# A change to a kernel

A Trainium2 kernel in Tile for eight cores. Each change is traced through the code before it is run; then its result is given, and at the end why.

## The inputs

From the reference program:

~~~python
kernel_name = 'mk_flamingo_gated_d2_seqx_r8_06e8e5'
~~~

The reference program's inputs, by name, type and shape, before any split over the cores:

~~~text
x: bfloat16 [32, 128, 128]
ctx_1024: bfloat16 [32, 128, 128]
g_xattn: bfloat16 [2]
g_ffn: bfloat16 [2]
L0_xattn_Wq: bfloat16 [128, 128]
L0_xattn_bq: bfloat16 [128]
L0_xattn_Wk: bfloat16 [128, 128]
L0_xattn_bk: bfloat16 [128]
L0_xattn_Wv: bfloat16 [128, 128]
L0_xattn_bv: bfloat16 [128]
L0_xattn_Wo: bfloat16 [128, 128]
L0_xattn_bo: bfloat16 [128]
L0_ffn_Wg: bfloat16 [128, 8]
L0_ffn_W1: bfloat16 [8, 128, 256]
L0_ffn_W2: bfloat16 [8, 256, 128]
L1_xattn_Wq: bfloat16 [128, 128]
L1_xattn_Wkv: bfloat16 [128, 256]
L1_ffn_gate_w: bfloat16 [8, 128]
L1_ffn_w1: bfloat16 [8, 128, 512]
L1_ffn_b1: bfloat16 [8, 512]
L1_ffn_w2: bfloat16 [8, 512, 128]
L1_ffn_b2: bfloat16 [8, 128]
~~~

## The kernel

This version passes the check below.

~~~python
import numpy as np
import ml_dtypes
import concourse.bass as bass
import concourse.tile as tile
from concourse import mybir
from concourse.kernels.custom_comms.mesh import (
    tile_mesh_allgather_device,
    tile_mesh_alltoall_device,
)
BF = mybir.dt.bfloat16
F16 = mybir.dt.float16
F32 = mybir.dt.float32
I32 = mybir.dt.int32
U32 = mybir.dt.uint32
ACT = mybir.ActivationFunctionType
ALU = mybir.AluOpType
AX = mybir.AxisListType
NB = 4
P = 128
H = 16
E = 8
CAP = 512
KEY_SHIFT = 10
STEPS = (61200, 3600, 212, 13, 1, 0)
NS = len(STEPS) - 1
SAFE = 60.0
EXP_SET = "natural_log_exp_and_others"
USE_IF = True
IF_ENGINES = (mybir.EngineType.PE, mybir.EngineType.DVE, mybir.EngineType.Activation)
Y0_DVE = (3, 4, 5)
DG_POOL = (3, 6)
SPLIT = 2
TOK_GROUPS = ((0, 2), (2, 4))
GROUPS = [list(range(8))]
def input_shard_spec():
    return {"x": (("core_a", "core_b", "hbm"), None, None),
            "ctx_1024": (("core_a", "core_b", "hbm"), None, None)}
def _consts():
    p = np.arange(P)
    a = {"ident": np.eye(P)}
    b = {"cent": np.eye(P) - 1.0 / P,
         "mask16": (p[:, None] // 8 == np.arange(16)[None, :])}
    q = p % 64
    hs = np.zeros((P, 8))
    for h in range(8):
        hs[:, h] = (q < 32) & (p // 64 * 4 + q // 8 == h)
    b["hsel"] = hs
    f = {"ident32": np.eye(P)}
    m = np.zeros((P, 4))
    for j in range(4):
        m[:, j] = np.where(q < 32, q // 8 == j, (q < 36) & (q - 32 == j))
    f["mask"] = m
    f["ksel"] = ((q >= 32) * 1.0)[:, None]
    w = (p // 8 + 1.0)[:, None]
    f["thr0"] = w * STEPS[0]
    f["dw"] = np.concatenate([w * (STEPS[i + 1] - STEPS[i]) for i in range(NS)], 1)
    f["pre0"] = w * STEPS[1]
    f["steps"] = np.concatenate([np.full((P, 17), STEPS[i]) for i in range(NS)], 1)
    def pack(d, dt):
        off, cols, o = {}, [], 0
        for k, v in d.items():
            v = np.asarray(v, np.float64)
            off[k] = (o, o + v.shape[1])
            o += v.shape[1]
            cols.append(v)
        return np.ascontiguousarray(np.concatenate(cols, 1).astype(dt)), off
    return pack(a, ml_dtypes.bfloat16), pack(b, ml_dtypes.bfloat16), pack(f, np.float32)
def kernel(tc, ins, outs):
    nc = tc.nc
    out = outs[0]
    consts = []
    for n, (arr, off) in enumerate(_consts()):
        consts.append((nc.inline_tensor(arr, name=f"const{n}"), list(arr.shape), off))
    from contextlib import ExitStack
    st = ExitStack()
    with st:
        cp = st.enter_context(tc.sbuf_pool(name="cp", bufs=1))
        st.enter_context(tc.manual_schedule(engines={mybir.EngineType.Activation, mybir.EngineType.PE, mybir.EngineType.DVE, mybir.EngineType.Pool}))
        wk = st.enter_context(tc.sbuf_pool(name="wk", bufs=2))
        ps_s = st.enter_context(tc.psum_pool(name="ps_s", bufs=2))
        ps_a = st.enter_context(tc.psum_pool(name="ps_a", bufs=4))
        def T(shape, dt, name):
            return cp.tile(shape, dt, name=name)
        def W(shape, dt, name, bufs=2):
            return wk.tile(shape, dt, name=name, bufs=bufs)
        def PS(shape, dt, name):
            return ps_a.tile(shape, dt, name=name, tag="a")
        def BS(b):
            return slice(b * P, (b + 1) * P)
        ct = [T(s, F32 if i == 2 else BF, f"ct{i}") for i, (_, s, _) in enumerate(consts)]
        def C(i, k):
            o = consts[i][2][k]
            return ct[i][:, o[0]:o[1]]
        x_sb = T([P, NB, P], BF, "x_sb")
        ctx_sb = T([P, NB, P], BF, "ctx_sb")
        w4 = T([P, 4, P], BF, "w4")
        names4 = ("L0_xattn_Wq", "L0_xattn_Wk", "L0_xattn_Wv", "L0_xattn_Wo")
        brow = T([1, 2, 2, 2, 64], BF, "brow")
        nc.vector.memset(brow[:, 0], 0.0)
        nc.vector.memset(brow[:, 1], 1.0)
        wq0p = T([P, 2, 2, 64], BF, "wq0p")
        wk0p = T([P, 2, 2, 64], BF, "wk0p")
        wq1p = T([P, 2, 2, 64], BF, "wq1p")
        wk1p = T([P, 2, 2, 64], BF, "wk1p")
        for t in (wq0p, wk0p, wq1p, wk1p):
            nc.gpsimd.memset(t[:], 0.0)
        nc.sync.dma_start(out=x_sb[:], in_=ins["x"][:, :, :].rearrange("b p d -> p b d"))
        nc.scalar.dma_start(out=ctx_sb[:], in_=ins["ctx_1024"][:, :, :].rearrange("b p d -> p b d"))
        nc.scalar.dma_start(out=ct[0][:], in_=consts[0][0][:, :])
        nc.scalar.preload_act_table_set(EXP_SET)
        nc.sync.dma_start(out=w4[:, 1, :], in_=ins[names4[1]][:, :])
        nc.sync.dma_start(out=w4[:, 0, :], in_=ins[names4[0]][:, :])
        nc.sync.dma_start(out=ct[2][:], in_=consts[2][0][:, :])
        for i, k in ((1, "L0_xattn_bk"), (0, "L0_xattn_bq")):
            nc.sync.dma_start(out=brow[:, i].rearrange("o a s r -> o (a s) r")[:, :, 0:32],
                              in_=ins[k][:].rearrange("(o a r) -> o a r", o=1, a=4))
        nc.sync.dma_start(out=w4[:, 2, :], in_=ins[names4[2]][:, :])
        nc.sync.dma_start(out=w4[:, 3, :], in_=ins[names4[3]][:, :])
        nc.sync.dma_start(out=ct[1][:], in_=consts[1][0][:, :])
        g4 = T([P, 4], BF, "g4")
        nc.sync.dma_start(out=g4[:, 0:2], in_=ins["g_xattn"][:].rearrange("(o d) -> o d", o=1).broadcast_to([P, 2]))
        nc.sync.dma_start(out=g4[:, 2:4], in_=ins["g_ffn"][:].rearrange("(o d) -> o d", o=1).broadcast_to([P, 2]))
        bvo = T([P, 2], BF, "bvo")
        nc.sync.dma_start(out=bvo[:, 0:1], in_=ins["L0_xattn_bv"][:].rearrange("(p o) -> p o", o=1))
        nc.sync.dma_start(out=bvo[:, 1:2], in_=ins["L0_xattn_bo"][:].rearrange("(p o) -> p o", o=1))
        bo_r = T([1, P], BF, "bo_r")
        nc.sync.dma_start(out=bo_r[:], in_=ins["L0_xattn_bo"][:].rearrange("(o d) -> o d", o=1))
        wg0 = T([P, E], BF, "wg0")
        nc.sync.dma_start(out=wg0[:], in_=ins["L0_ffn_Wg"][:, :])
        w1_0 = T([P, E, 256], BF, "w1_0")
        nc.sync.dma_start(out=w1_0[:], in_=ins["L0_ffn_W1"][:, :, :].rearrange("e d f -> d e f"))
        w2_0 = T([P, E, 2, P], BF, "w2_0")
        nc.sync.dma_start(out=w2_0[:], in_=ins["L0_ffn_W2"][:, :, :].rearrange("e (p c) d -> p e c d", c=2))
        wq1 = T([P, P], BF, "wq1")
        nc.sync.dma_start(out=wq1[:], in_=ins["L1_xattn_Wq"][:, :])
        wkv1 = T([P, 2 * P], BF, "wkv1")
        nc.sync.dma_start(out=wkv1[:], in_=ins["L1_xattn_Wkv"][:, :])
        gw_sb = T([E, P], BF, "gw_sb")
        nc.sync.dma_start(out=gw_sb[:], in_=ins["L1_ffn_gate_w"][:, :])
        b2_sb = T([E, P], BF, "b2_sb")
        nc.sync.dma_start(out=b2_sb[:], in_=ins["L1_ffn_b2"][:, :])
        w1_1 = T([P, E, 512], BF, "w1_1")
        nc.sync.dma_start(out=w1_1[:], in_=ins["L1_ffn_w1"][:, :, :].rearrange("e d f -> d e f"))
        w1_r = T([P, E, 512], BF, "w1_r")
        nc.sync.dma_start(out=w1_r[:], in_=ins["L1_ffn_w1"][:, P - 1:P, :].rearrange("e d f -> d e f").broadcast_to([P, E, 512]))
        w2_1 = T([P, E, 4, P], BF, "w2_1")
        nc.sync.dma_start(out=w2_1[:], in_=ins["L1_ffn_w2"][:, :, :].rearrange("e (p c) d -> p e c d", c=4))
        ident = C(0, "ident")
        ident32 = C(2, "ident32")
        ones_r = T([1, P], BF, "ones_r")
        nc.vector.memset(ones_r[:], 1.0)
        mhalf = T([P, NB, 1], F32, "mhalf")
        nc.gpsimd.memset(mhalf[:], -0.5)
        eps = T([P, 1], F32, "eps")
        nc.vector.memset(eps[:], 1e-5)
        eidx = T([P, NB, E], U32, "eidx")
        for e in range(E):
            nc.gpsimd.memset(eidx[:, :, e:e + 1], E - 1 - e)
        ident8 = T([P, P, E], BF, "ident8")
        nc.gpsimd.tensor_copy(ident8[:], ident.unsqueeze(2).to_broadcast([P, P, E]))
        mex = T([P, 2, P], BF, "mex")
        nc.gpsimd.memset(mex[:], 0.0)
        xn_d = T([P, NB, P], BF, "xn_d")
        nc.gpsimd.memset(xn_d[:, :, P - 1:P], 1.0)
        class LN:
            def __init__(self, xs, name, raw=None):
                self.xs, self.raw, self.name = xs, raw, name
                self.mv = T([P, NB, 2], F32, "mv" + name)
                self.rstd = T([P, NB, 1], F32, "rstd" + name)
                self.xt = T([P, NB, P], BF, "xt" + name)
                self.xns, self.pl, self.st, self.nm, self.nb = {}, {}, {}, {}, {}
                if raw is not None:
                    self.pr = T([P, NB, E], F32, "pr" + name)
                    self.ex = T([P, NB, E], F32, "ex" + name)
            def stats_only(self, b):
                stt = W([P, 6], F32, "stt", bufs=4)
                nc.vector.bn_stats(stt[:], self.xs[:, b, :])
                nc.vector.bn_aggr(self.mv[:, b, :], stt[:])
            def bn(self, b):
                self.st[b] = W([P, 6], F32, "stt", bufs=4)
                nc.vector.bn_stats(self.st[b][:], self.xs[:, b, :])
            def aggr(self, b):
                nc.vector.bn_aggr(self.mv[:, b, :], self.st[b][:])
            def stats(self, bs):
                for b in bs:
                    self.bn(b)
                for b in bs:
                    self.aggr(b)
            def rstds(self, r, act=False):
                if not act:
                    nc.gpsimd.tensor_scalar(self.rstd[:, r], self.mv[:, r, 1:2], 1e-5, None, ALU.add)
                    nc.gpsimd.tensor_tensor(self.rstd[:, r], self.rstd[:, r], mhalf[:, r], ALU.pow)
                    return
                nc.scalar.activation(self.rstd[:, r], self.mv[:, r, 1:2], ACT.Ln, bias=eps[:, 0:1])
                nc.scalar.activation(self.rstd[:, r], self.rstd[:, r], ACT.Exp, scale=-0.5)
            def negmax(self, r, pl):
                self.pl[r.start] = pl
                nm = W([P, r.stop - r.start, 1], F32, "nm")
                self.nm[r.start] = nm
                nc.vector.tensor_reduce(nm[:], pl, axis=AX.X, op=ALU.max, negate=True)
            def nbias(self, r):
                nb = W([P, r.stop - r.start, 1], F32, "nb")
                self.nb[r.start] = nb
                nc.vector.tensor_tensor(nb[:], self.nm[r.start][:], self.rstd[:, r], ALU.mult)
            def softmax_a(self, r):
                for b in range(r.start, r.stop):
                    i = b - r.start
                    nc.scalar.activation(self.ex[:, b], self.pl[r.start][:, i], ACT.Exp, bias=self.nb[r.start][:, i], scale=self.rstd[:, b])
            def softmax_b(self, r):
                n = r.stop - r.start
                ex = self.ex[:, r]
                rs = W([P, n, 1], F32, "rs")
                nc.vector.tensor_reduce(rs[:], ex, axis=AX.X, op=ALU.add)
                yield
                nc.vector.reciprocal(rs[:], rs[:])
                yield
                nc.vector.tensor_tensor(self.pr[:, r], ex, rs[:].to_broadcast([P, n, E]), ALU.mult)
            def xn(self, b):
                self.xns[b] = W([P, P], BF, "xn", bufs=4)
                nc.vector.tensor_scalar(self.xns[b][:], self.xs[:, b, :], self.mv[:, b, 0:1], self.rstd[:, b, :], ALU.subtract, ALU.mult)
            def xn_t(self, b, pt):
                nc.tensor.transpose(pt, self.xns[b][:], ident)
        def kproj(wkp, bias, hf, kb, dve=False):
            pk = PS([P, 512], F32, "pk")
            nc.tensor.matmul(pk[:], lhsT=wkp[:, hf].rearrange("p s r -> p (s r)"), rhs=ctxT[:], start=True, stop=True)
            if dve:
                nc.vector.tensor_scalar(kb[:, hf, :], pk[:], bias, None, ALU.add)
            else:
                nc.scalar.activation(kb[:, hf, :], pk[:], ACT.Identity, bias=bias)
        def kmask(kt, hf, kb, js=range(4)):
            for j in js:
                nc.vector.tensor_scalar(kt[:, hf, j, :], kb[:, hf, :], C(2, "mask")[:, j:j + 1], None, ALU.mult)
        def vproj(wv, v):
            pv = PS([P, NB, P], F32, "pv")
            for b in range(NB):
                nc.tensor.matmul(pv[:, b, :], lhsT=ctxT[:, BS(b)], rhs=wv, start=True, stop=True)
            return lambda: nc.vector.tensor_copy(v[:].rearrange("p b h e -> p (b h) e")[:, :, 0:8], pv[:].rearrange("p b (h e) -> p (b h) e", e=8))
        vs = [T([P, NB, H, 9], BF, f"v{i}") for i in range(2)]
        for v in vs:
            nc.gpsimd.memset(v[:, :, :, 8:9], 1.0)
        sqs = {}
        def square(src, name):
            sqs[name] = W([P, 2, 512], BF, "sq")
            for hf in range(2):
                nc.gpsimd.tensor_tensor(sqs[name][:, hf], src[:, hf], src[:, hf], ALU.mult)
        def square_b(src, name, b0, b1):
            if name not in sqs:
                sqs[name] = W([P, 2, 512], BF, "sq")
            c = slice(b0 * P, b1 * P)
            nc.gpsimd.tensor_tensor(sqs[name][:, :, c], src[:, :, c], src[:, :, c], ALU.mult)
        def sqmax_a(name, pn, now=True):
            sq = sqs[name]
            for hf in range(2):
                for b in range(NB):
                    nc.tensor.matmul(pn[:, hf * NB + b, :], lhsT=sq[:, hf, BS(b)], rhs=C(1, "hsel"), start=True, stop=True)
            mm = T([P, 1], F32, "sqm" + name)
            def rest():
                nc.vector.tensor_reduce(mm[:], pn.rearrange("p a h -> p (a h)"), axis=AX.X, op=ALU.max)
                return mm
            return rest() if now else rest
        def sqmax_b(mm, name, pm, now=True):
            nc.tensor.transpose(pm, mm[:], ident32)
            mx = T([1, 1], F32, "sqx" + name)
            def rest():
                nc.vector.tensor_reduce(mx[:], pm, axis=AX.X, op=ALU.max)
                return mx
            return rest() if now else rest
        class Attn:
            def __init__(self, ln, wqp, bq, kt, v, scale, name, split=False):
                self.split = split
                self.ln, self.wqp, self.bq, self.kt, self.v, self.scale = ln, wqp, bq, kt, v, scale
                self.qt = T([P, 2, 512], BF, "qt" + name)
                self.flag = T([1, 1], I32, "flag" + name)
                self.name = name
                self.sT, self.pT, self.bankA, self.o, self.banks = {}, {}, {}, {}, {}
            def q(self, b, pq):
                for hf in range(2):
                    nc.tensor.matmul(pq[:, hf, :], lhsT=self.wqp[:, hf].rearrange("p s r -> p (s r)"), rhs=self.ln.xt[:, b, :], start=True, stop=True)
                nc.scalar.activation(self.qt[:, :, BS(b)], pq, ACT.Copy)
            def q_all(self, hf, dve=False):
                pq = PS([P, 512], F32, "pqa")
                nc.tensor.matmul(pq[:], lhsT=self.wqp[:, hf].rearrange("p s r -> p (s r)"), rhs=self.ln.xt[:].rearrange("p b t -> p (b t)"), start=True, stop=True)
                if dve:
                    nc.vector.tensor_scalar(self.qt[:, hf, :], pq[:], self.bq[:, hf:hf + 1], None, ALU.add)
                else:
                    nc.scalar.activation(self.qt[:, hf, :], pq[:], ACT.Identity, bias=self.bq[:, hf:hf + 1])
            def check(self, qmx, kmx):
                ok = W([1, 1], F32, "ok")
                nc.vector.tensor_tensor(ok[:], qmx[:], kmx[:], ALU.mult)
                nc.vector.tensor_scalar(self.flag[:], ok[:], (SAFE / self.scale) ** 2, None, ALU.is_gt)
            def unit(self, u):
                return (u // 2, u % 2) if self.split else (u // 4 * 2 + u % 2, u // 2 % 2)
            def redo(self, b, reuse=True):
                qt, kt = self.qt, self.kt
                if True:
                    for hf in range(2):
                        sm = ps_s.tile([P, 2, 4, P], F32, name="sm", tag="s")
                        for s in range(2):
                            rs = slice(64 * s, 64 * s + 32)
                            nc.tensor.matmul(sm[:, s], lhsT=qt[rs, hf, BS(b)], rhs=kt[rs, hf, :, BS(b)], start=True, stop=True)
                        nc.vector.tensor_reduce(mex[:, hf].rearrange("p (s r) -> p s r", s=2)[:, :, 32:36], sm[:], axis=AX.X, op=ALU.max, negate=True)
                    pm = ps_s.tile([P, 2, P], BF, name="pm", tag="s")
                    for hf in range(2):
                        nc.tensor.transpose(pm[:, hf, :], mex[:, hf, :], ident)
                    for s in range(2):
                        nc.vector.tensor_copy(qt[64 * s + 32:64 * s + 36, :, BS(b)], pm[64 * s + 32:64 * s + 36, :, :])
                for u in (v for v in range(8) if self.unit(v)[0] == b):
                    self.S(u)
                    self.exp(u)
                    self.av(u, reuse)
            def S(self, u):
                b, hf = self.unit(u)
                sT = ps_s.tile([P, 2, 4, P], F32, name="sT", tag="s")
                self.sT[u] = sT
                for j in range(4):
                    for s in range(2):
                        rs = slice(64 * s, 64 * s + 64)
                        nc.tensor.matmul(sT[:, s, j, :], lhsT=self.kt[rs, hf, j, BS(b)], rhs=self.qt[rs, hf, BS(b)], start=True, stop=True)
            def exp(self, u):
                pT = W([P, 8, P], BF, "pT", bufs=4)
                self.pT[u] = pT
                nc.scalar.activation(pT[:], self.sT[u][:].rearrange("p s j q -> p (s j) q"), ACT.Exp, scale=self.scale)
            def av(self, u, reuse=False):
                b, hf = self.unit(u)
                if not reuse and (u % 4 == 0 or (self.split and u == 6)):
                    self.alloc(b)
                po = self.po(b)
                for h in range(8):
                    nc.tensor.matmul(po[:, hf * 8 + h, :], lhsT=self.pT[u][:, h, :], rhs=self.v[:, b, hf * 8 + h, :], start=True, stop=True)
            def alloc(self, b):
                self.bankA[b // 2] = self.banks[b] = PS([P, 512], F32, "bankA")
                if not self.split or b == 0:
                    self.banks[b + 1] = self.banks[b]
            def po(self, b):
                i = 0 if self.split and b >= 2 else b % 2
                return self.banks[b][:, 144 * i:144 * i + 144].rearrange("p (h e) -> p h e", e=9)
            def norm(self, g):
                po = self.bankA[g][:, 0:288].rearrange("p (h e) -> p h e", e=9)
                rc = W([P, 2 * H, 1], F32, "rc")
                nc.vector.reciprocal(rc[:], po[:, :, 8:9])
                o = W([P, 2 * H, 8], BF if self.name == "0" else F32, "o" + self.name)
                nc.vector.tensor_tensor(o[:], po[:, :, 0:8], rc[:].to_broadcast([P, 2 * H, 8]), ALU.mult)
                self.o[g] = o[:].rearrange("p (b h) e -> p b (h e)", b=2)
            def norm1(self, b):
                po = self.po(b)
                rc = W([P, H, 1], F32, "rc1")
                nc.vector.reciprocal(rc[:], po[:, :, 8:9])
                o = W([P, H, 8], F32, "o1b")
                nc.vector.tensor_tensor(o[:], po[:, :, 0:8], rc[:].to_broadcast([P, H, 8]), ALU.mult)
                return o[:].rearrange("p h e -> p (h e)")
        def tiebroken(pr, name):
            k = T([P, NB, E], F32, "tb" + name)
            nc.vector.tensor_scalar(k[:].bitcast(U32), pr[:].bitcast(U32), 0xFFFFFFF8, None, ALU.bitwise_and)
            nc.vector.tensor_tensor(k[:].bitcast(U32), k[:].bitcast(U32), eidx[:], ALU.bitwise_or)
            return k
        lnA = LN(x_sb, "a")
        lnA.stats(range(NB))
        lnA.rstds(slice(0, NB), True)
        pc = PS([P, NB, P], BF, "ptc")
        for b in range(NB):
            nc.tensor.transpose(pc[:, b, :], ctx_sb[:, b, :], ident)
        ctxT = T([P, 512], BF, "ctxT")
        nc.scalar.activation(ctxT[:], pc[:].rearrange("p b k -> p (b k)"), ACT.Copy)
        pw = PS([P, 4, P], BF, "ptw")
        for i in (1, 0):
            nc.tensor.transpose(pw[:, i, :], w4[:, i, :], ident)
            nc.vector.tensor_copy((wq0p, wk0p)[i][:, :, :, 0:32], pw[:, i, :].rearrange("p (a s r) -> p a s r", a=2, s=2))
        pbc = PS([P, 4], F32, "pbc")
        for i in range(4):
            nc.tensor.matmul(pbc[:, i:i + 1], lhsT=brow[:, i // 2, i % 2].rearrange("o s r -> o (s r)"), rhs=ones_r[:, 0:1], start=True, stop=True)
        bcol = T([P, 4], F32, "bcol")
        nc.vector.tensor_copy(bcol[:], pbc[:])
        kb0 = T([P, 2, 512], BF, "kb0")
        kt0 = T([P, 2, 4, 512], BF, "kt0")
        kproj(wk0p, bcol[:, 2:3], 0, kb0)
        pnx = PS([P, NB, P], BF, "pnx")
        for b in range(NB):
            lnA.xn(b)
            nc.tensor.transpose(pnx[:, b, :], lnA.xns[b][:], ident)
        kmask(kt0, 0, kb0)
        nc.scalar.activation(lnA.xt[:], pnx[:], ACT.Copy)
        at0 = Attn(lnA, wq0p, bcol[:, 0:2], kt0, vs[0], 8 ** -0.5, "0")
        at0.q_all(0)
        kproj(wk0p, bcol[:, 3:4], 1, kb0, dve=True)
        at0.S(0)
        at0.q_all(1, dve=True)
        at0.S(1)
        for i in (2, 3):
            nc.tensor.transpose(pw[:, i, :], w4[:, i, :], ident)
        kmask(kt0, 1, kb0)
        wom = T([P, 144], BF, "wom")
        wv0 = T([P, P], BF, "wv0")
        nc.vector.tensor_copy(wv0[:], pw[:, 2, :])
        wv0t, wo0t = wv0[:], wom[:, 0:128]
        bo2 = T([1, 144], BF, "bo2")
        tg = T([P, 4], F32, "tg")
        x1 = T([P, NB, P], F32, "x1")
        lnB = LN(x1, "b", raw=True)
        pr0 = lnB.pr
        key_i = T([P, NB, E], U32, "key_i")
        key = T([P, NB, E], F32, "key")
        k16 = T([P, NB, E, 16], F32, "k16")
        krep = T([P, NB, P], F32, "krep")
        xrT = T([P, NB, P], BF, "xrT")
        wc = T([P, 2, E], BF, "wc")
        fs = {}
        def hilo(src, hi, lo, name, p=P, scale=1.0):
            f = T([p, E], F32, name)
            nc.vector.tensor_scalar(f[:], src, scale, None, ALU.mult)
            yield
            nc.vector.tensor_copy(hi, f[:])
            yield
            nc.vector.tensor_tensor(lo, f[:], hi, ALU.subtract)
        def both(*gens):
            gens = list(gens)
            while gens:
                gens = [g for g in gens if next(g, gens) is None]
        prep = {}
        def prep0(u):
            if u == 0:
                nc.scalar.activation(tg[:], g4[:], ACT.Exp, scale=2.0)
                nc.vector.tensor_scalar(tg[:], tg[:], 1.0, None, ALU.add)
                pm = PS([P, 512], F32, "pm0")
                nc.tensor.matmul(pm[0:1, 0:128], lhsT=bvo[:, 0:1], rhs=wo0t, start=True, stop=True)
                nc.tensor.matmul(pm[:, 128:129], lhsT=wo0t, rhs=bvo[:, 0:1], start=True, stop=True)
                nc.tensor.matmul(pm[:, 136:144], lhsT=C(1, "cent"), rhs=wg0[:], start=True, stop=True)
                wch = hilo(pm[:, 136:144], wc[:, 0], wc[:, 1], "wcf")
                next(wch)
                nc.vector.reciprocal(tg[:], tg[:])
                next(wch)
                nc.vector.tensor_tensor(bo2[:, 0:128], pm[0:1, 0:128], bo_r[:], ALU.add)
                next(wch, None)
                prep["bcol"] = T([P, 1], BF, "bcol2")
                nc.vector.tensor_tensor(prep["bcol"][:], pm[:, 128:129], bvo[:, 1:2], ALU.add)
                nc.vector.tensor_scalar(tg[:], tg[:], -2.0, 1.0, ALU.mult, ALU.add)
            if u == 1:
                prep["pxr"] = pxr = PS([P, NB, P], BF, "pxr")
                for b in range(NB):
                    nc.tensor.transpose(pxr[:, b, :], x_sb[:, b, :], ident)
                nc.vector.tensor_copy(xrT[:], pxr[:])
            if u == 2:
                pm = PS([P, 512], F32, "pm2")
                for i in range(2):
                    nc.tensor.matmul(pm[:, 144:152], lhsT=w4[:, 3, :], rhs=wc[:, i], start=i == 0, stop=i == 1)
                for i in range(2):
                    nc.tensor.matmul(pm[0:1, 152:160], lhsT=prep["bcol"][:], rhs=wc[:, i], start=i == 0, stop=i == 1)
                both(hilo(pm[:, 144:152], wom[:, 128:136], wom[:, 136:144], "mf", scale=tg[:, 0:1]),
                     hilo(pm[0:1, 152:160], bo2[:, 128:136], bo2[:, 136:144], "bf", p=1, scale=tg[0:1, 0:1]))
        oTs, bankB = {}, {}
        c8 = lambda ap: ap.rearrange("p (a h) -> p a h", h=8)
        R = lambda g: slice(2 * g, 2 * g + 2)
        pb3 = lambda ap: ap.rearrange("p (b d) -> p b d", b=2)
        def c_ot(g):
            pot = pb3(at0.bankA[g][:, 288:416].bitcast(BF))
            for i in range(2):
                nc.tensor.transpose(pot[:, i], at0.o[g][:, i], ident)
            oTs[g] = W([P, 2, P], BF, "oT")
            nc.vector.tensor_copy(oTs[g][:], pot)
        def c_px(g):
            if g not in bankB:
                bankB[g] = PS([P, 512], F32, "bankB")
            px = bankB[g][:, 0:272].rearrange("p (b d) -> p b d", b=2)
            for i in range(2):
                nc.tensor.matmul(px[:, i], lhsT=ones_r[:], rhs=bo2[:, 0:136], start=True, stop=False)
                nc.tensor.matmul(px[:, i, 128:136], lhsT=ones_r[:], rhs=bo2[:, 136:144], start=False, stop=False)
                for k in range(2):
                    nc.tensor.matmul(px[:, i, 128:136], lhsT=xrT[:, 2 * g + i], rhs=wc[:, k], start=False, stop=False)
                nc.tensor.matmul(px[:, i, 128:136], lhsT=oTs[g][:, i], rhs=wom[:, 136:144], start=False, stop=False)
                nc.tensor.matmul(px[:, i], lhsT=oTs[g][:, i], rhs=wom[:, 0:136], start=False, stop=True)
        pxv = lambda g: bankB[g][:, 0:272].rearrange("p (b d) -> p b d", b=2)
        def c_x1(g):
            nc.vector.scalar_tensor_tensor(x1[:, R(g)], pxv(g)[:, :, 0:128], tg[:, 0:1], x_sb[:, R(g)], ALU.mult, ALU.add)
        def c_nm(g):
            lnB.negmax(R(g), pxv(g)[:, :, 128:136])
        def c_key(g):
            nc.vector.tensor_scalar(key_i[:, R(g)], pr0[:, R(g)].bitcast(U32), KEY_SHIFT, None, ALU.logical_shift_right)
            nc.vector.tensor_copy(k16[:, R(g)].rearrange("p b e w -> p (b e) w"), key_i[:, R(g)].rearrange("p b e -> p (b e)").unsqueeze(2).to_broadcast([P, 2 * E, 16]))
        def c_kt(g):
            for i in range(2):
                nc.tensor.transpose(at0.bankA[g][:, i * P:(i + 1) * P], k16[:, 2 * g + i].rearrange("p e w -> p (e w)"), ident32)
        def c_krep(g):
            nc.scalar.activation(krep[:, R(g)], pb3(at0.bankA[g][:, 0:256]), ACT.Copy)
        def c_xn(g):
            pt = pb3(bankB[g][:, 272:400].bitcast(BF))
            for i in range(2):
                lnB.xn(2 * g + i)
            for i in range(2):
                lnB.xn_t(2 * g + i, pt[:, i])
            nc.vector.tensor_copy(lnB.xt[:, R(g)], pt)
            nc.vector.tensor_copy(key[:, R(g)], key_i[:, R(g)])
        def check(at, kb, pa, pb_, kmx=None):
            q_m = sqmax_a("q" + at.name, pa[0])
            k_m = None if kb is None else sqmax_a("k" + at.name, pa[1])
            yield
            q_x = sqmax_b(q_m, "q" + at.name, pb_[0])
            if kb is not None:
                kmx = sqmax_b(k_m, "k" + at.name, pb_[1])
            yield
            at.check(q_x, kmx)
        v_copy = vproj(wv0t, vs[0])
        v_copy()
        nc.vector.tensor_copy(wo0t, pw[:, 3, :])
        square(at0.qt[:], "q0")
        square(kb0[:], "k0")
        nc.gpsimd.tensor_copy(wq1p[:, :, :, 0:32], wq1[:].rearrange("p (a s r) -> p a s r", a=2, s=2))
        nc.gpsimd.tensor_copy(wk1p[:, :, :, 0:32], wkv1[:, 0:P].rearrange("p (a s r) -> p a s r", a=2, s=2))
        for u in range(8):
            at0.exp(u)
            if 0 < u < 7:
                at0.S(u + 1)
            if u:
                at0.av(u - 1)
            if 0 < u < 4:
                prep0(u - 1)
            if u == 4:
                at0.norm(0)
            if u == 5:
                c_ot(0)
                pck0 = PS([P, 512], F32, "pck0")
                ck0 = check(at0, kb0, (c8(pck0[:, 0:64]), c8(pck0[:, 64:128])), (pck0[0:1, 128:256], pck0[0:1, 256:384]))
                next(ck0)
            if u == 6:
                c_px(0)
                next(ck0)
            if u == 7:
                next(ck0, None)
        at0.av(7)
        def fallback0(g):
            for b in (2 * g, 2 * g + 1):
                at0.redo(b)
            if g == 0:
                at0.norm(0)
                c_ot(0)
                c_px(0)
        if USE_IF:
            f0 = nc.values_load(at0.flag[:], engines=IF_ENGINES, min_val=0, max_val=1)
            for g in range(2):
                with tc.If(f0 == 1, preferred_fallthrough_block=False):
                    fallback0(g)
        at0.norm(1)
        c_x1(0)
        c_ot(1)
        for b in (0, 1):
            lnB.bn(b)
        c_nm(0)
        for b in (0, 1):
            lnB.aggr(b)
        lnB.rstds(R(0), True)
        c_px(1)
        kt1 = T([P, 2, 4, 512], BF, "kt1")
        kb1 = T([P, 2, 512], BF, "kb1")
        pk1 = ps_s.tile([P, 2, 512], F32, name="pk1", tag="s")
        pv1 = ps_s.tile([P, 2, 512], F32, name="pv1", tag="s")
        pv1v = pv1[:, 0].rearrange("p (b t) -> p b t", b=NB)
        for hf in range(2):
            nc.tensor.matmul(pk1[:, hf], lhsT=wk1p[:, hf].rearrange("p s r -> p (s r)"), rhs=ctxT[:], start=True, stop=True)
        c_x1(1)
        lnB.nbias(R(0))
        lnB.softmax_a(R(0))
        for b in (2, 3):
            lnB.bn(b)
        c_nm(1)
        for b in (2, 3):
            lnB.aggr(b)
        lnB.rstds(R(1), True)
        for b in range(NB):
            nc.tensor.matmul(pv1v[:, b], lhsT=ctxT[:, BS(b)], rhs=wkv1[:, P:2 * P], start=True, stop=True)
        sb0 = lnB.softmax_b(R(0))
        next(sb0)
        lnB.nbias(R(1))
        next(sb0)
        lnB.softmax_a(R(1))
        next(sb0, None)
        c_key(0)
        c_kt(0)
        nc.scalar.activation(kb1[:, 0, :], pk1[:, 0], ACT.Identity, bias=C(2, "ksel"))
        c_krep(0)
        for _ in lnB.softmax_b(R(1)):
            pass
        c_key(1)
        c_kt(1)
        c_krep(1)
        nc.scalar.activation(kb1[:, 1, :], pk1[:, 1], ACT.Identity, bias=C(2, "ksel"))
        nc.scalar.activation(vs[1][:].rearrange("p b h e -> p (b h) e")[:, :, 0:8], pv1v.rearrange("p b (h e) -> p (b h) e", e=8), ACT.Copy)
        c_xn(0)
        c_xn(1)
        kall = T([P, NB * P], F32, "kall")
        tile_mesh_alltoall_device(tc, kall[:], krep[:].rearrange("p b t -> p (b t)"), "R (S w) f -> S (w R) f", sizes={"w": 16}, replica_groups=GROUPS)
        square(kb1[:], "k1")
        for j in range(4):
            nc.gpsimd.tensor_tensor(kt1[:, 1, j, :], kb1[:, 1, :], C(2, "mask")[:, j:j + 1].to_broadcast([P, 512]), ALU.mult)
        y0 = T([P, E, NB, P], BF, "y0")
        xtB = lnB.xt[:].rearrange("p b t -> p (b t)")
        hT0, py0 = {}, {}
        def ffn0_up(e):
            pu = ps_s.tile([P, 2, 512], F32, name="pu", tag="s")
            for c in range(2):
                nc.tensor.matmul(pu[:, c, :], lhsT=w1_0[:, e, :].rearrange("p (f c) -> p c f", c=2)[:, c, :], rhs=xtB, start=True, stop=True)
            hT0[e] = W([P, 2, 512], BF, "hT0", bufs=3)
            nc.scalar.activation(hT0[e][:], pu[:], ACT.Gelu)
        def ffn0_down(e, evac=True):
            py0[e] = PS([P, NB, P], F32, "py")
            for b in range(NB):
                for c in range(2):
                    nc.tensor.matmul(py0[e][:, b, :], lhsT=hT0[e][:, c, BS(b)], rhs=w2_0[:, e, c, :], start=c == 0, stop=c == 1)
            if evac:
                ffn0_evac(e)
        def ffn0_evac(e):
            if e in Y0_DVE:
                nc.vector.tensor_copy(y0[:, e], py0[e][:])
            else:
                nc.scalar.activation(y0[:, e], py0[e][:], ACT.Copy)
        thr = C(2, "thr0")
        junk = T([P, 512], BF, "junk")
        jk = T([P, 17], F32, "jk")
        mask16 = C(1, "mask16")
        pre = C(2, "pre0")
        ffn0_up(0)
        psr = PS([P, 512], F32, "psr")
        pn1 = psr[:, 0:64]
        gsum = T([E, 1], F32, "gsum")
        gwc = T([E, P], F32, "gwc")
        lnD_raw = T([P, E], F32, "gwT")
        tb0 = T([P, NB, E], F32, "tb0")
        prg = T([P, NB, E], F32, "prg")
        gaps = {}
        def gap(i):
            if i < 4:
                kmask(kt1, 0, kb1, (i,))
            if i == 0:
                nc.vector.tensor_scalar(tb0[:].bitcast(U32), pr0[:].bitcast(U32), 0xFFFFFFF8, None, ALU.bitwise_and)
            if i == 1:
                nc.vector.tensor_tensor(tb0[:].bitcast(U32), tb0[:].bitcast(U32), eidx[:], ALU.bitwise_or)
            if i == 2:
                nc.vector.tensor_scalar(prg[:], pr0[:], tg[:, 2:3], None, ALU.mult)
            if i == 3:
                nc.vector.tensor_scalar(gwc[:], gw_sb[:], gsum[:], None, ALU.subtract)
                gaps["m"] = gaps["m"]()
            if i == 4:
                gaps["kmx"] = gaps["x"]()
                nc.vector.tensor_copy(lnD_raw[:], gaps["pm"][:, 128:128 + E])
        def gap_pe(i):
            if i == 0:
                ffn0_up(1)
            if i == 2:
                gaps["m"] = sqmax_a("k1", pn1.rearrange("p (a h) -> p a h", h=8), False)
            if i == 3:
                gaps["pm"] = psr[:, 64:200]
                gaps["x"] = sqmax_b(gaps["m"], "k1", psr[0:1, 64:192], False)
                nc.tensor.transpose(gaps["pm"][:, 128:128 + E], gwc[:], ident32[0:E, 0:E])
        nc.vector.tensor_reduce(gsum[:], gw_sb[:], axis=AX.X, op=ALU.add)
        nc.vector.tensor_scalar(gsum[:], gsum[:], 1.0 / P, None, ALU.mult)
        for i in range(NS):
            cnt = T([P, 1], F16, f"cnt{i}")
            nc.vector.tensor_scalar(junk[:], kall[:], thr, 0.0, ALU.is_ge, ALU.add, accum_out=cnt[:])
            gap(i)
            pct = psr[:, 200 + 16 * i:216 + 16 * i]
            nc.tensor.matmul(pct, lhsT=cnt[:].to_broadcast([P, P]), rhs=mask16, start=True, stop=True)
            gap_pe(i)
            d = T([P, 1], F32, f"d{i}")
            nc.vector.tensor_scalar(jk[:, 0:16], pct, CAP - 0.5, 0.0, ALU.is_ge, ALU.add, accum_out=d[:])
            nthr = T([P, 1], F32, f"thr{i + 1}")
            nc.vector.scalar_tensor_tensor(nthr[:], d[:], float(STEPS[i]), pre, ALU.mult, ALU.add)
            if i + 1 < NS:
                npre = T([P, 1], F32, f"pre{i + 1}")
                nc.vector.tensor_tensor(npre[:], nthr[:], C(2, "dw")[:, i + 1:i + 2], ALU.add)
                pre = npre[:]
            thr = nthr[:]
            ffn0_down(i, evac=i not in Y0_DVE)
            if i + 2 < E:
                ffn0_up(i + 2)
        tall = T([P, 8, 1], F32, "tall")
        tile_mesh_allgather_device(tc, tall[:], thr, "R p f -> S p R f", replica_groups=GROUPS)
        ffn0_down(5, evac=False)
        ffn0_up(7)
        ffn0_evac(3)
        sel = T([P, NB, E], F32, "sel")
        nc.vector.tensor_tensor(sel[:], key[:], tall[:].rearrange("p e o -> p o e").to_broadcast([P, NB, E]), ALU.is_ge)
        val = T([P, NB, E], F32, "val")
        nc.vector.scalar_tensor_tensor(val[:], sel[:], 2.0 ** -60, tb0[:], ALU.add, ALU.mult)
        best = T([P, NB, 1], F32, "best")
        nc.vector.tensor_reduce(best[:], val[:], axis=AX.X, op=ALU.max)
        ffn0_evac(4)
        nc.vector.tensor_tensor(val[:], val[:], best[:].to_broadcast([P, NB, E]), ALU.is_equal)
        ffn0_down(6)
        gate = T([P, NB, E], BF, "gate0")
        nc.vector.tensor_tensor(gate[:], val[:], prg[:], ALU.mult)
        ffn0_down(7)
        nc.scalar.preload_act_table_set(EXP_SET)
        x2 = T([P, NB, P], F32, "x2")
        lnC = LN(x2, "c")
        x3 = T([P, NB, P], F32, "x3")
        at1 = Attn(lnC, wq1p, None, kt1, vs[1], 128 ** -0.5, "1", split=True)
        pbank, pqs, dgs = {}, {}, {}
        pzs = {}
        def p0_dve(b):
            dgs[b] = W([P, P, E], BF, "dg8", bufs=4)
            (nc.gpsimd if b == 3 else nc.vector).tensor_tensor(dgs[b][:], ident8[:], gate[:, b:b + 1, :].to_broadcast([P, P, E]), ALU.mult)
        def p0_pe(b, i=0):
            if i == 0:
                pbank[b] = PS([P, 512], F32, "pbank")
            else:
                pbank[b] = pbank[b - 1]
            pzs[b] = pbank[b][:, i * P:(i + 1) * P]
            for e in range(E):
                nc.tensor.matmul(pzs[b], lhsT=dgs[b][:, :, e], rhs=y0[:, e, b, :], start=e == 0, stop=e == E - 1)
        def p1(b0, b1):
            nc.vector.tensor_tensor(x2[:, b0:b1], pbank[b0][:, 0:(b1 - b0) * P].rearrange("p (b d) -> p b d", b=b1 - b0), x1[:, b0:b1], ALU.add)
            lnC.stats(range(b0, b1))
        def p_t(b0, b1):
            n = b1 - b0
            pt = pbank[b0][:, 256:256 + 64 * n].bitcast(BF).rearrange("p (b d) -> p b d", b=n)
            for b in range(b0, b1):
                lnC.xn(b)
                lnC.xn_t(b, pt[:, b - b0])
            nc.vector.tensor_copy(lnC.xt[:, b0:b1], pt)
        def p_q(b0, b1, dve=True):
            n = b1 - b0
            pq = PS([P, 2, n * P], F32, "pq")
            for hf in range(2):
                nc.tensor.matmul(pq[:, hf], lhsT=wq1p[:, hf].rearrange("p s r -> p (s r)"), rhs=lnC.xt[:, b0:b1].rearrange("p b t -> p (b t)"), start=True, stop=True)
            if dve:
                nc.vector.tensor_copy(at1.qt[:, :, b0 * P:b1 * P], pq[:])
            else:
                nc.scalar.activation(at1.qt[:, :, b0 * P:b1 * P], pq[:], ACT.Copy)
        lnD = LN(x3, "d", raw=True)
        pr1 = lnD.pr
        xrs = {}
        def d_x3(g):
            at1.norm(g)
            nc.vector.scalar_tensor_tensor(x3[:, R(g)], at1.o[g], tg[:, 1:2], x2[:, R(g)], ALU.mult, ALU.add)
            lnD.stats(range(2 * g, 2 * g + 2))
        def d_x3b(b):
            o = at1.norm1(b)
            nc.vector.scalar_tensor_tensor(x3[:, b], o, tg[:, 1:2], x2[:, b], ALU.mult, ALU.add)
            lnD.stats(range(b, b + 1))
        def d_bank(g):
            bankB[g] = PS([P, 512], F32, "bankB")
        def d_tr(bs):
            for b in bs:
                nc.tensor.transpose(bankB[b // 2][:, (b % 2) * P:(b % 2 + 1) * P], x3[:, b, :], ident32)
        xr = T([P, NB, P], F32, "xr")
        def d_raw(r):
            i, n = r.start % 2, r.stop - r.start
            nc.scalar.activation(xr[:, r], bankB[r.start // 2][:, i * P:(i + n) * P].rearrange("p (b d) -> p b d", b=n), ACT.Copy)
        def d_lg(r):
            i, n = r.start % 2, r.stop - r.start
            lg = bankB[r.start // 2][:, 256 + 8 * i:256 + 8 * (i + n)].rearrange("p (b e) -> p b e", b=n)
            for j in range(n):
                nc.tensor.matmul(lg[:, j], lhsT=xr[:, r.start + j], rhs=lnD_raw[:], start=True, stop=True)
            lnD.negmax(r, lg)
        def d_xn(g):
            pt = pb3(bankB[g][:, 272:400].bitcast(BF))
            for i in range(2):
                b = 2 * g + i
                nc.vector.tensor_scalar(xn_d[:, b, 0:P - 1], x3[:, b, 0:P - 1], lnD.mv[:, b, 0:1], lnD.rstd[:, b, :], ALU.subtract, ALU.mult)
            for i in range(2):
                nc.tensor.transpose(pt[:, i], xn_d[:, 2 * g + i, :], ident)
            nc.vector.tensor_copy(lnD.xt[:, R(g)], pt)
        def d_sm(r):
            lnD.nbias(r)
            lnD.softmax_a(r)
        def d_sm2(r):
            for _ in lnD.softmax_b(r):
                pass
        def warm(n):
            pw = ps_s.tile([P, 512], F32, name="pwarm", tag="s")
            for _ in range(n):
                nc.tensor.matmul(pw[:], lhsT=w2_1[:, 0, 0, :], rhs=w1_1[:, 0, :], start=True, stop=True)
        def p1b(b):
            nc.vector.tensor_tensor(x2[:, b], pzs[b], x1[:, b], ALU.add)
            lnC.bn(b)
        def p_xn(b, pt):
            lnC.xn(b)
            lnC.xn_t(b, pt)
        p0_dve(0)
        ffn0_evac(5)
        p0_dve(3)
        nc.gpsimd.tensor_tensor(w1_1[:], w1_1[:], w1_r[:], ALU.subtract)
        nc.sync.dma_start(out=w1_1[P - 1:P].rearrange("o e f -> o (e f)"), in_=ins["L1_ffn_b1"][:, :].rearrange("(o e) f -> o (e f)", o=1))
        p0_pe(0)
        p0_dve(1)
        p0_pe(1)
        p0_dve(2)
        p1b(0)
        lnC.aggr(0)
        lnC.rstds(slice(0, 1), True)
        p0_pe(2)
        p1b(1)
        lnC.aggr(1)
        lnC.rstds(slice(1, 2), True)
        pts = [pbank[b][:, 256:320].bitcast(BF) for b in (0, 1)]
        p_xn(0, pts[0])
        p1b(2)
        nc.vector.tensor_copy(lnC.xt[:, 0], pts[0])
        p_q(0, 1, dve=False)
        p0_pe(3, 1)
        p_xn(1, pts[1])
        at1.S(0)
        at1.alloc(0)
        p1b(3)
        nc.vector.tensor_copy(lnC.xt[:, 1], pts[1])
        lnC.aggr(2)
        lnC.aggr(3)
        lnC.rstds(slice(2, 4), True)
        at1.exp(0)
        at1.S(1)
        p_q(1, 2)
        square_b(at1.qt[:], "q1", 0, 2)
        p_t(2, 4)
        at1.exp(1)
        at1.S(2)
        p_q(2, 4)
        square_b(at1.qt[:], "q1", 2, 4)
        at1.av(0)
        at1.exp(2)
        at1.S(3)
        at1.av(1)
        at1.exp(3)
        at1.S(4)
        at1.av(2)
        at1.exp(4)
        at1.S(5)
        at1.av(3)
        at1.exp(5)
        d_x3(0)
        lnD.rstds(R(0))
        pck = PS([P, 512], F32, "pck")
        ck = check(at1, None, (c8(pck[:, 0:64]),), (pck[0:1, 128:256],), gaps["kmx"])
        at1.S(6)
        at1.av(4)
        at1.exp(6)
        at1.S(7)
        next(ck)
        at1.exp(7)
        at1.av(5)
        d_bank(0)
        d_tr((0, 1))
        d_raw(R(0))
        next(ck)
        at1.av(6)
        next(ck, None)
        at1.av(7)
        def fallback1(g):
            for b in (2 * g, 2 * g + 1):
                at1.redo(b, reuse=g == 1)
            if g == 0:
                d_x3(0)
                lnD.rstds(R(0), True)
                d_tr((0, 1))
                d_raw(R(0))
        if USE_IF:
            f1 = nc.values_load(at1.flag[:], engines=IF_ENGINES, min_val=0, max_val=1)
            for g in range(2):
                with tc.If(f1 == 1, preferred_fallthrough_block=False):
                    fallback1(g)
        d_x3b(2)
        d_lg(R(0))
        d_bank(1)
        d_tr((2,))
        d_x3b(3)
        d_raw(slice(2, 3))
        d_sm(R(0))
        d_lg(slice(2, 3))
        lnD.rstds(slice(2, 4), True)
        d_tr((3,))
        d_raw(slice(3, 4))
        d_xn(0)
        d_sm(slice(2, 3))
        d_lg(slice(3, 4))
        d_sm(slice(3, 4))
        d_xn(1)
        xtD = lnD.xt[:].rearrange("p b t -> p (b t)")
        def gate_weights():
            d_sm2(slice(0, NB))
            tb1 = tiebroken(pr1, "1")
            m1 = T([P, NB, 1], F32, "t1")
            nc.vector.tensor_reduce(m1[:], tb1[:], axis=AX.X, op=ALU.max)
            k2 = T([P, NB, E], F32, "k2")
            nc.vector.tensor_tensor(k2[:], tb1[:], m1[:].to_broadcast([P, NB, E]), ALU.is_lt)
            nc.vector.tensor_tensor(k2[:], k2[:], tb1[:], ALU.mult)
            m2 = T([P, NB, 1], F32, "t2")
            nc.vector.tensor_reduce(m2[:], k2[:], axis=AX.X, op=ALU.max)
            g1 = T([P, NB, E], F32, "g1")
            nc.vector.tensor_tensor(g1[:], tb1[:], m2[:].to_broadcast([P, NB, E]), ALU.is_ge)
            nc.vector.tensor_tensor(g1[:], g1[:], pr1[:], ALU.mult)
            sm = T([P, NB, 1], F32, "t3")
            nc.vector.tensor_reduce(sm[:], g1[:], axis=AX.X, op=ALU.add)
            nc.vector.tensor_scalar(sm[:], sm[:], 1e-9, None, ALU.add)
            nc.vector.reciprocal(sm[:], sm[:])
            nc.vector.tensor_scalar(sm[:], sm[:], tg[:, 3:4], None, ALU.mult)
            nc.vector.tensor_tensor(g1[:], g1[:], sm[:].to_broadcast([P, NB, E]), ALU.mult)
            nc.vector.tensor_copy(g1b[:], g1[:])
            return g1
        g1b = T([P, NB, E], BF, "g1b")
        def bias2(b0, b1):
            n = b1 - b0
            pgt = PS([P, 512], F32, "pgt")
            gv = pgt[0:E, 256:256 + 64 * n].bitcast(BF).rearrange("p (b d) -> p b d", b=n)
            for i in range(n):
                nc.tensor.transpose(gv[:, i], g1b[:, b0 + i, :], ident)
            g1T = W([E, n, P], BF, "g1T")
            nc.vector.tensor_copy(g1T[:], gv)
            yield
            pb2 = pgt[:, 0:128 * n].rearrange("p (b d) -> p b d", b=n)
            for i in range(n):
                nc.tensor.matmul(pb2[:, i, :], lhsT=g1T[:, i, :], rhs=b2_sb[:], start=True, stop=True)
            nc.vector.tensor_tensor(x4[:, b0:b1], pb2, x4[:, b0:b1], ALU.add)
        x4 = T([P, NB, P], F32, "x4")
        hT1, up_done = {}, {}
        mine = T([P, NB, P], BF, "mine")
        def up1(seg):
            e, b0, b1 = seg
            n = (b1 - b0) * P
            hT1[seg] = W([P, 4, 256], BF, "hT1", bufs=4)
            pu = ps_s.tile([P, 4, 256], F32, name="pu1", tag="s")
            for c in range(4):
                nc.tensor.matmul(pu[:, c, 0:n], lhsT=w1_1[:, e, :].rearrange("p (f c) -> p c f", c=4)[:, c, :], rhs=xtD[:, b0 * P:b1 * P], start=True, stop=True)
            nc.scalar.activation(hT1[seg][:, :, 0:n], pu[:, :, 0:n], ACT.Gelu)
        def down1(seg):
            e, b0, b1 = seg
            py = PS([P, b1 - b0, P], F32, "py1")
            for b in range(b0, b1):
                for c in range(4):
                    nc.tensor.matmul(py[:, b - b0, :], lhsT=hT1[seg][:, c, BS(b - b0)], rhs=w2_1[:, e, c, :], start=c == 0, stop=c == 3)
            for b in range(b0, b1):
                seen[b] += 1
                nc.vector.scalar_tensor_tensor(mine[:, b, :] if seen[b] == E else x4[:, b, :], py[:, b - b0, :], g1[:, b, e:e + 1],
                                               x4[:, b, :] if seen[b] > 1 else x3[:, b, :], ALU.mult, ALU.add)
            if seen[b0] == E:
                send(b0, b1)
        def send(b0, b1):
            n = (b1 - b0) * P
            every = T([P, 8, n], BF, f"every{b0}")
            tile_mesh_allgather_device(tc, every[:], mine[:, b0:b1].rearrange("p b d -> p (b d)"), "R p f -> S p R f", replica_groups=GROUPS)
            oview = out[:, :, :].rearrange("(r b) p d -> p b r d", r=8)
            eview = every[:].rearrange("p r (b d) -> p b r d", b=b1 - b0)
            for b in range(b0, b1):
                nc.sync.dma_start(out=oview[:, b], in_=eview[:, b - b0])
        seen = [0] * NB
        items = [(e, 0, 2) for e in range(E)] + [(e, 2, 4) for e in range(E - SPLIT)]
        items += [(e, b, b + 1) for b in (2, 3) for e in range(E - SPLIT, E)]
        up1(items[0])
        up1(items[1])
        g1 = gate_weights()
        for i in range(1, len(items) + 1):
            if i + 1 < len(items):
                up1(items[i + 1])
            down1(items[i - 1])
            if i in (3, 11):
                bias = bias2(*items[i][1:])
                next(bias)
            if i in (4, 12):
                next(bias, None)
~~~

## The check

Each version is built for the chip and then run in the instruction-level simulator with its race detector on. The run must end, and the outputs must be finite and agree with the reference within bounds. A version can fail by a data race, a semaphore race, a deadlock, NaN or inf, wrong values, a read of memory that it has not written, or a refusal by the build. The simulator fills memory that was never written with NaN and refuses most reads of bytes that still belong to an earlier tile. Tile gives a tile its slot at its first write; tiles of one tag take their slots in the order in which the code first writes them, while other ready work may be reordered; a deadlock over slots is found when the kernel is built. The race detector takes semaphore waits and drains, with what follows from them, as order. Queue order serves between TensorE's matmuls and transposes, except in the row-tile case below; on another engine it does not order a compute instruction's write after an earlier compute instruction's read, whatever the distance. It also counts as data races, when nothing orders them, two engines on one PSUM bank and 32-partition quadrant, reads included; two matmuls from different row tiles of one tiling mode into one bank and quadrant; and two Pool instructions in which different Q7 cores both read or both write the same 16 partitions, the cores being counted from each operand's start partition. A wait on an engine's compute instruction covers its earlier compute instructions. Most reads of SBUF or PSUM bytes last written under another tensor's name are refused, padding included.

## Change 1, to the kernel above

~~~diff
--- before.py
+++ after.py
@@ -277,6 +277,11 @@
                 for hf in range(2):
                     nc.tensor.matmul(pq[:, hf, :], lhsT=self.wqp[:, hf].rearrange("p s r -> p (s r)"), rhs=self.ln.xt[:, b, :], start=True, stop=True)
                 nc.scalar.activation(self.qt[:, :, BS(b)], pq, ACT.Copy)
+            def q_pe(self, hf):
+                self.pq = PS([P, 512], F32, "pqa")
+                nc.tensor.matmul(self.pq[:], lhsT=self.wqp[:, hf].rearrange("p s r -> p (s r)"), rhs=self.ln.xt[:].rearrange("p b t -> p (b t)"), start=True, stop=True)
+            def q_ev(self, hf):
+                nc.scalar.activation(self.qt[:, hf, :], self.pq[:], ACT.Identity, bias=self.bq[:, hf:hf + 1])
             def q_all(self, hf, dve=False):
                 pq = PS([P, 512], F32, "pqa")
                 nc.tensor.matmul(pq[:], lhsT=self.wqp[:, hf].rearrange("p s r -> p (s r)"), rhs=self.ln.xt[:].rearrange("p b t -> p (b t)"), start=True, stop=True)
@@ -383,7 +388,7 @@
         at0.q_all(0)
         kproj(wk0p, bcol[:, 3:4], 1, kb0, dve=True)
         at0.S(0)
-        at0.q_all(1, dve=True)
+        at0.q_pe(1)
         at0.S(1)
         for i in (2, 3):
             nc.tensor.transpose(pw[:, i, :], w4[:, i, :], ident)
@@ -454,7 +459,8 @@
             pot = pb3(at0.bankA[g][:, 288:416].bitcast(BF))
             for i in range(2):
                 nc.tensor.transpose(pot[:, i], at0.o[g][:, i], ident)
-            oTs[g] = W([P, 2, P], BF, "oT")
+            if g not in oTs:
+                oTs[g] = T([P, 2, P], BF, f"oT{g}")
             nc.vector.tensor_copy(oTs[g][:], pot)
         def c_px(g):
             if g not in bankB:
@@ -489,25 +495,30 @@
             nc.vector.tensor_copy(lnB.xt[:, R(g)], pt)
             nc.vector.tensor_copy(key[:, R(g)], key_i[:, R(g)])
         def check(at, kb, pa, pb_, kmx=None):
-            q_m = sqmax_a("q" + at.name, pa[0])
-            k_m = None if kb is None else sqmax_a("k" + at.name, pa[1])
+            q_m = sqmax_a("q" + at.name, pa[0], False)
+            k_m = None if kb is None else sqmax_a("k" + at.name, pa[1], False)
+            q_m = q_m()
+            k_m = k_m and k_m()
             yield
-            q_x = sqmax_b(q_m, "q" + at.name, pb_[0])
-            if kb is not None:
-                kmx = sqmax_b(k_m, "k" + at.name, pb_[1])
+            q_x = sqmax_b(q_m, "q" + at.name, pb_[0], False)
+            k_x = None if kb is None else sqmax_b(k_m, "k" + at.name, pb_[1], False)
             yield
+            q_x = q_x()
+            kmx = k_x() if k_x else kmx
             at.check(q_x, kmx)
-        v_copy = vproj(wv0t, vs[0])
-        v_copy()
-        nc.vector.tensor_copy(wo0t, pw[:, 3, :])
-        square(at0.qt[:], "q0")
-        square(kb0[:], "k0")
-        nc.gpsimd.tensor_copy(wq1p[:, :, :, 0:32], wq1[:].rearrange("p (a s r) -> p a s r", a=2, s=2))
-        nc.gpsimd.tensor_copy(wk1p[:, :, :, 0:32], wkv1[:, 0:P].rearrange("p (a s r) -> p a s r", a=2, s=2))
         for u in range(8):
             at0.exp(u)
+            if u == 0:
+                at0.q_ev(1)
             if 0 < u < 7:
                 at0.S(u + 1)
+            if u == 1:
+                vproj(wv0t, vs[0])()
+                nc.vector.tensor_copy(wo0t, pw[:, 3, :])
+                square(at0.qt[:], "q0")
+                square(kb0[:], "k0")
+                nc.gpsimd.tensor_copy(wq1p[:, :, :, 0:32], wq1[:].rearrange("p (a s r) -> p a s r", a=2, s=2))
+                nc.gpsimd.tensor_copy(wk1p[:, :, :, 0:32], wkv1[:, 0:P].rearrange("p (a s r) -> p a s r", a=2, s=2))
             if u:
                 at0.av(u - 1)
             if 0 < u < 4:
@@ -520,7 +531,6 @@
                 ck0 = check(at0, kb0, (c8(pck0[:, 0:64]), c8(pck0[:, 64:128])), (pck0[0:1, 128:256], pck0[0:1, 256:384]))
                 next(ck0)
             if u == 6:
-                c_px(0)
                 next(ck0)
             if u == 7:
                 next(ck0, None)
@@ -531,12 +541,12 @@
             if g == 0:
                 at0.norm(0)
                 c_ot(0)
-                c_px(0)
         if USE_IF:
             f0 = nc.values_load(at0.flag[:], engines=IF_ENGINES, min_val=0, max_val=1)
             for g in range(2):
                 with tc.If(f0 == 1, preferred_fallthrough_block=False):
                     fallback0(g)
+        c_px(0)
         at0.norm(1)
         c_x1(0)
         c_ot(1)
~~~

### Trace

1. Hunks in order.
 - `q_pe`/`q_ev` added: a PSUM tile "pqa" of tag "a" is filled by PE, and later evacuated by ScalarE into `qt[:, hf]`.
 - `at0.q_all(1, dve=True)` becomes `at0.q_pe(1)`.
 - `oTs[g]` moves from the two-slot `wk` tag to a persistent `cp` tile, `oT0` or `oT1`.
 - `check` defers its reductions; it touches `pck0`, `pck` and the small sqm/sqx tiles.
 - `vproj`, the `wo0t` copy, both `square` calls and the `wq1p`/`wk1p` copies move into u == 1.
 - `at0.q_ev(1)` goes into u == 0.
 - `c_px(0)` leaves u == 6 and the fallback, and now follows both If blocks; `bankB[0]` is affected.

2. Is `qt[:, 1]` written before its first read? `unit(u)` without split gives `(u // 4 * 2 + u % 2, u // 2 % 2)`: u=0 is (0,0), u=1 is (1,0), u=2 is (0,1). S(0) and S(1) read only hf 0, which `q_all(0)` writes. S(2) is emitted at u=1 and `q_ev(1)` at u=0, so the write is traced before the read. `square(at0.qt[:], "q0")` at u=1 reads both halves, after the same write. The split closes on the unit table.

3. Can ScalarE and PE block each other? ScalarE runs exp(0), q_ev(1), exp(1). PE runs S(0), q_pe(1), S(1), the two `pw` transposes, S(2), the `pv` matmuls, av(0). exp(0) needs S(0). q_ev(1) needs q_pe(1), which is ahead of S(1). S(2) needs q_ev(1), `kt0` half 1, and the "s" slot that exp(0) frees. Nothing ahead of q_ev(1) on ScalarE waits on S(2). On DVE, `kmask(kt0, 1, kb0)` needs only the kproj evacuation and the mask constant, and is before the loop. There is no cycle.

4. Slots of tag "a", four in number. First writes run ptc, ptw, pbc, pk, pnx, pqa(0), pk(1), pqa(1), pv, bankA(0), pm0, pxr, pm2, bankA(1), pck0, bankB(0), bankB(1). `pw` stays held until the `wo0t` copy, now in u=1.
 - At pqa(1): `pw`, pqa(1), and possibly pk(1) and pqa(0), both drained by instructions traced earlier.
 - At pv: `pw`, pqa(1), pv.
 - At bankA(0): PE needs a fourth slot, which is present even if pqa(1) were still held. S(2) has already forced q_ev(1).
 - At pm0: `pw`, pv and bankA(0) leave one slot. The pv copy and `wo0t` copy are DVE work ahead of prep0's DVE work, and need nothing from pm0.
 - At pck0: bankA(0), bankA(1), pck0; pxr and pm2 were drained at u=2 and u=3.
 - At bankB(0) and bankB(1): with both bankA tiles these make four, and pck0 must be gone. Its last readers are the two `sqx` reductions at u=7, before the flag load.
 No wait points forward.

5. Does the moved block still feed its readers? At u=1 the order is exp(1), S(2), `vproj(wv0t, vs[0])()`, the `wo0t` copy, squares, av(0), prep0(0). `wv0t` is copied from `pw[:, 2]` before the loop. av(0) reads `vs[0]`, whose columns 0..7 come from the v copy and column 8 from the early memset. prep0(0) uses `wo0t` as lhsT and rhs after its copy. The squares are read at u=5. `wq1p` and `wk1p` are read after the If blocks. Each write precedes its read in the trace, so Tile has a dependency to turn into a wait.

6. Operands of `q_ev`: ScalarE reads fp32 PSUM, takes a [P,1] fp32 bias `self.bq[:, hf:hf + 1]` from `bcol`, and writes bf16 to SBUF. That is func(scale * in + bias), as the Trainium skill describes ScalarE, with the same sum as the DVE add. `Identity` is already used under the same loaded set by `kproj`. `self.pq` collides with no method.

7. `check`, layer 0. At u=5 PE issues eight q and eight k matmuls into disjoint columns of `pck0`, each start and stop with its own columns; nothing accumulates, so a bit cleared by the second group loses no sum. Both reductions follow. At u=6 the transposes write columns 128:256 and 256:384 of partition 0, all after DVE's reads of the bank. At u=7 both max reductions and `at.check` run. The closures return tiles: `k_m and k_m()` yields the tile, or None for layer 1. `if k_x` tests a closure or None, never a tile. Could a third resumption be skipped? `next(ck0, None)` at u == 7 and `next(ck, None)` each run the tail, so the flag is written before `values_load`.

8. `check`, layer 1. `pck` now lives until the reduction after av(6). av(6) allocates at `self.split and u == 6`. Live then: the av(4) bank, `pck`, bankB(0), the new bank: four. The av(0) bank was released by d_x3(0), earlier on DVE and dependent only on av(0) to av(3). So av(6) gets its slot without needing pck's release. In fallback1(0) av allocates one more bank; by then pck is released, since the flag depends on its last read. It fits.

9. The If blocks. With flag 0, oT0 comes from c_ot(0) at u=5. With flag 1, `norm(0)` and `c_ot(0)` rewrite that same tile, since `if g not in oTs` keeps it; the later `c_px(0)` reads the same name on either path. A fresh rotating tile there would have left an unwritten read; the persistent tile removes that. The redo of blocks 2 and 3 writes bankA(1), not oT0. `bankB[0]` is first written outside the conditional. `c_px(0)` needs `bo2`, `wom` columns 128:144, `xrT` and `wc`, all from prep0 at u=1..3.

10. PSUM sharing after the move. `c_px(0)` on PE writes bankB(0) while `norm(1)` on DVE reads bankA(1): different tiles, different banks. `c_x1(0)` reads bankB(0) after its matmuls through the dependency. Row tiles of S go to `sT[:, s]`, a 2 KiB stride, so the two strips use different banks; q_pe writes another tile.

11. Space: two oT tiles of 256 bytes per partition replace two slots of the same size. One `pqa` tile replaces another. Nothing grows.

12. Weighing. The riskiest new access is `c_px(0)` reading `oTs[0]` after a conditional rewrite, closed by `if g not in oTs`; next is S(2) reading `qt[:, 1]`, closed by `at0.q_ev(1)` at u == 0. Slot counts reach four but never need a fifth. No fault was found, so the forecast is a pass, the remaining doubt being slot timing around the If blocks.

Verdict before the run: it passes the check (chance of passing: 89 in 100).

### Result

The version passed the check.

## Why change 1 passed

A near version read memory that it had not written, or went out of bounds:

~~~text
concourse.bass_interp.WorkerFailure: Worker process crashed during simulation: 1 (exit code 1), 2 (exit code 1), 3 (exit code 1), 4 (exit code 1), 5 (exit code 1), 6 (exit code 1), 7 (exit code 1), 8 (exit code 1)
Worker 1 raised RuntimeError: Attempt to read data for sbuf tensor oT_645 (id: 100) accessed memory that's uninitialized
(The other workers' errors are in this exception's `raised`, and on stderr.)
~~~

From that version to this one:

~~~diff
--- before.py
+++ after.py
@@ -460,5 +460,6 @@
             for i in range(2):
                 nc.tensor.transpose(pot[:, i], at0.o[g][:, i], ident)
-            oTs[g] = W([P, 2, P], BF, "oT")
+            if g not in oTs:
+                oTs[g] = T([P, 2, P], BF, f"oT{g}")
             nc.vector.tensor_copy(oTs[g][:], pot)
         def c_px(g):
~~~

The change moves `c_px(0)` from u == 6 to after both If blocks, so its read of `oTs[0]` now follows a conditional rewrite. `fallback0(0)` calls `c_ot(0)` again inside `tc.If(f0 == 1, ...)`. Python traces that arm always; the engines execute it only when the flag is 1.

In the near version `c_ot` ran `oTs[g] = W([P, 2, P], BF, "oT")` on each call. The call in the arm therefore rebound `oTs[0]` to a new tile whose only write, `nc.vector.tensor_copy(oTs[g][:], pot)`, lies in the arm. With the arm not taken, `c_px(0)` read that tile unwritten. The message names `oT_645` and says "uninitialized"; that the reader is one of the `c_px(0)` matmuls, and that the flag was 0, is likely, since the message names neither.

Here `if g not in oTs` keeps the tile made at u == 5. The arm overwrites it under the same name, and either path leaves it written.

In the kernel before the change, the same rebinding was harmless: `c_px(0)` ran at u == 6 on the first tile and again inside the arm on the second, so no read after the join used `oTs[0]`. The rule comes from the code and the message.

On a chip. No chip run of this version is shown, and a pass in the simulator leaves that open.

The trace in hindsight. The forecast was right. Step 9 decided it: it saw that a fresh rotating tile would leave an unwritten read, and closed it with `if g not in oTs`; the near version's run bears this out.

Step 8 holds in "The av(0) bank was released by d_x3(0), earlier on DVE", though `fallback1(0)` calls `d_x3(0)` again, whose `norm(0)` reads `bankA[0]`. Under `split`, `redo(0, reuse=False)` reaches `av` with u = 0, and `alloc(0)` rebinds `bankA[0]` there, so the first bank is indeed free and the count of four stands; the step did not show that rebinding.

Step 11 is false in "two oT tiles of 256 bytes per partition": a `[P, 2, P]` tile in bf16 takes 2 x 128 x 2 = 512 bytes per partition. The two slots that they replace have that same size, so its conclusion that nothing grows stands.

The pass settles the slot doubt left in step 12 for the build. The fallback arms' values are likely not run.

To carry over. When a read is moved from before or inside a conditional arm to after it, check whether a helper called in the arm allocates a new tile and rebinds the name that the later read uses; the tile must also be written when the arm is skipped.
